# A change to a kernel

A Trainium2 kernel in raw Bass. Each change is traced through the code before it is run; then its result is given, and at the end why.

## The inputs

From the reference program:

~~~python
kernel_name = 'mk_vit_tower_d1_tok_img1024_r4_f1b3a9'
~~~

The reference program's inputs, by name, type and shape:

~~~text
x: float32 [32, 3, 96, 96]
L0_tok_W: float32 [256, 768]
L0_tok_b: float32 [256]
L0_tok_class_token: float32 [1, 1, 256]
L0_tok_pos_embedding: float32 [1, 37, 256]
L0_attn_ln1_w: float32 [256]
L0_attn_ln1_b: float32 [256]
L0_attn_q_w: float32 [256, 256]
L0_attn_q_b: float32 [256]
L0_attn_k_w: float32 [256, 256]
L0_attn_k_b: float32 [256]
L0_attn_v_w: float32 [256, 256]
L0_attn_v_b: float32 [256]
L0_attn_o_w: float32 [256, 256]
L0_attn_o_b: float32 [256]
L0_attn_ln2_w: float32 [256]
L0_attn_ln2_b: float32 [256]
L0_attn_fc_w: float32 [1024, 256]
L0_attn_fc_b: float32 [1024]
L0_attn_proj_w: float32 [256, 1024]
L0_attn_proj_b: float32 [256]
L0_ffn_gate_w: float32 [16, 256]
L0_ffn_Wg: float32 [16, 1024, 256]
L0_ffn_Wu: float32 [16, 1024, 256]
L0_ffn_Wd: float32 [16, 256, 1024]
L0_ffn_Sg: float32 [512, 256]
L0_ffn_Su: float32 [512, 256]
L0_ffn_Sd: float32 [256, 512]
~~~

## The kernel

This version passes the check below. Parts that the changes do not touch are left out, as marked.

~~~python
from contextlib import ExitStack
import numpy as np
import concourse.bass as bass
from concourse import mybir
P = 128
IMAGES, GRID, PATCH_K = 32, 36, 768
SEQ = GRID + 1
T = IMAGES * SEQ
TILES = -(-T // P)
TP = TILES * P
D = 256
KC = D // P
TKC = PATCH_K // P
H, HD = 16, 16
HH = H // 2
MLP = 1024
MC = MLP // P
# ... lines 18 to 23 stand in the diff
BASE = SEQ + 2
BITS = 30
ROUNDS = BITS // 2
# ... lines 27 to 40 left out
K_ID, K_TRI = 0, P
# ... lines 42 to 45 left out
KCOLS = K_IOTA + HC
# ... lines 47 to 50 left out
U32 = mybir.dt.uint32
# ... lines 52 to 54 left out
class Step:
    def __init__(self, i, c):
        self.i, self.c, self.par = i, c, c % 2
    @property
    def n(self):
        return self.i * 2 + self.c
    @property
    def half(self):
        return self.i + self.c // 2
    def off(self, k):
        return Step(self.i, self.c + k)
    def times(self, per, plus):
        return self.i * (2 * per) + (self.c * per + plus)
def vit_tower(nc, patches, sel, wtok, base, wqkv, bias, wo, wfc, wproj, cols, gate,
              wsh, wsd, wex, consts, out):
    with ExitStack() as ctx:
        def sb(name, shape, dt=F32):
            return ctx.enter_context(nc.sbuf_tensor(name, shape, dt))
        def sem(name):
            return ctx.enter_context(nc.semaphore(name))
# ... lines 75 to 81 stand in the diff
            return bank[(3, 2)[j % 2]] if j < EARLY else bank[(3, 2, 5, 6)[j % 4]]
        ps_sd = [bank[b][:, h * D:(h + 1) * D] for b in (4, 7, 5, 6) for h in range(2)]
        ps_gate, ps_up, ps_down = (bank[2], bank[5]), (bank[3], bank[6]), (bank[4], bank[7])
        ps_xt, ps_ot = bank[0], bank[1]
        rows = nc.dram_tensor("token_rows", (TP, ROW), F32).ap()
        parts = nc.dram_tensor("bias_parts", (len(PARTS), BIASES), BF16).ap()
        kst = sb("kst", [P, KCOLS])
        ident = kst[:, K_ID:K_ID + P]
# ... lines 90 to 128 left out
        hsh_s = sb("hsh_s", [P, TP])
# ... lines 130 to 136 left out
        yT = sb("yT", [P, KC, TP])
# ... lines 138 to 152 left out
        iota_b = sb("iota_b", [P, HC], BF16)
        cgt = sb("cgt", [P, E])
        late16, n_hot, n_dig = late[:].bitcast(BF16), TILES * 2 * HC, TILES * E * 4
        onehot = [late16[:, b * n_hot:(b + 1) * n_hot].rearrange("p (t e c) -> p t e c", e=2, c=HC) for b in range(2)]
        digits = late16[:, 2 * n_hot:2 * n_hot + n_dig].rearrange("p (t e k) -> p t e k", e=E, k=4)
        slotf = sb("slotf", [HC, E, 4])
        warm = sb("warm", [1, 2])
        slot = sb("slot", [HC, E, 2], U32)
        gel_sh = sb("gel_sh", [P, 512])
        flat3 = lambda t: t[:].rearrange("p k n -> p (k n)")
        hshT = [flat3(wtok_s)[:, 0:TP], flat3(wqkv_s)[:, 0:TP], wex_s[1][:, WGU:WGU + TP], hsh_s[:]]
        as16 = lambda t: flat3(t).bitcast(F16)
        n16 = WGU // HALVES
        def w16(par, part, piece):
            if par == 0:
                return as16((wfc_s, wproj_s)[part])[:, piece * n16:(piece + 1) * n16]
            if part == 0:
                return as16(wsh_s)[:, piece * n16:(piece + 1) * n16]
# ... lines 171 to 180 stand in the diff
            taken += n
            assert taken <= SCRATCH
            return scratch[:, taken - n:taken]
        xgT = [part(KC * C).rearrange("p (k c) -> p k c", k=KC) for _ in range(2)]
        x16 = [[part(KC * C // 2).bitcast(F16).rearrange("p (k c) -> p k c", k=KC) for _ in range(2)] for _ in range(2)]
# ... lines 186 to 192 stand in the diff
        dn_in = [sem(f"dn_in{b}") for b in range(2)]
# ... lines 194 to 199 stand in the diff
        a_stats, a_shift, a_rstd, x0_made, xh_made = sem("a_stats"), sem("a_shift"), sem("a_rstd"), sem("x0_made"), sem("xh_made")
        xh_turned, xnT_made = sem("xh_turned"), sem("xnT_made")
        qk_done, v_done, neg_made, exp_made, v_made = sem("qk_done"), sem("v_done"), sem("neg_made"), sem("exp_made"), sem("v_made")
        qk_made = sem("qk_made")
        prod_made, num_done = sem("prod_made"), sem("num_done")
        attnT_made, o_done = sem("attnT_made"), sem("o_done")
        x1_made, c_stats, c_rstd, x2_made = sem("x1_made"), sem("c_stats"), sem("c_rstd"), sem("x2_made")
        x2_turned, x2T_made = sem("x2_turned"), sem("x2T_made")
        fc_done, hid_made = sem("fc_done"), sem("hid_made")
        proj_done, hx_made, h2_made = sem("proj_done"), sem("hx_made"), sem("h2_made")
        f_stats, f_rstd, y_made = sem("f_stats"), sem("f_rstd"), sem("y_made")
        y_turned, yT_made = sem("y_turned"), sem("yT_made")
        v_passed, a_passed, p_passed = sem("v_passed"), sem("a_passed"), sem("p_passed")
        v_chain, p_chain = sem("v_chain"), sem("p_chain")
        logits_done, centred, exps_made, scores_made = sem("logits_done"), sem("centred"), sem("exps_made"), sem("scores_made")
        cmp_made, counted = sem("cmp_made"), sem("counted")
        split_made, prefixed = sem("split_made"), sem("prefixed")
        digits_made, hot_made, slots_done, slots_made = sem("digits_made"), sem("hot_made"), sem("slots_done"), sem("slots_made")
        sgu_done, sgel_made, shid_made = sem("sgu_done"), sem("sgel_made"), sem("shid_made")
        sd_done, init_made = sem("sd_done"), sem("init_made")
        slot_copied = sem("slot_copied")
        row_in = [sem(f"row_in{b}") for b in range(2)]
        whi_made, wlo_made = sem("whi_made"), sem("wlo_made")
        xhi_made, xlo_made = sem("xhi_made"), sem("xlo_made")
        x_turned, xgT_made = sem("x_turned"), sem("xgT_made")
        egu_done, egel_made, ehid_made = sem("egu_done"), sem("egel_made"), sem("ehid_made")
        down_done, eoT_made, e_turned, eo_made = sem("down_done"), sem("eoT_made"), sem("e_turned"), sem("eo_made")
        scattered, weight_made = sem("scattered"), sem("weight_made")
        FOUND_LATE = 5
        BESIDE_PAIR = (range(0, 3), range(3, 6), range(6, 8), ())
        block = ctx.enter_context(nc.Block())
        SPAN = 2 * P
# ... lines 232 to 238 stand in the diff
        QUOTA = 4
        BESIDE = [max(0, min(QUOTA, STEPS - BEFORE - r * QUOTA)) or QUOTA for r in range(ROUNDS)]
        HIDE = {r: [j for j in range(EARLY, len(SHARED)) if max(1, -(-(4 * (j - EARLY + 1) - BEFORE) // QUOTA)) == r]
                for r in range(ROUNDS)}
        @block.sync
        def _(sp):
            def load_patch(s):
                sp.dma_start(patch_s[s.par][:], patches[s.n]).then_inc(patch_in[s.par], 16)
                sp.dma_start(sel_s[s.par][:], sel[s.n]).then_inc(patch_in[s.par], 16)
            sp.dma_start(wtok_s[:], wtok).then_inc(w_in["tok"], 16)
            load_patch(Step(0, 0))
            sp.dma_start(base_s[:], base).then_inc(w_in["tok"], 16)
            sp.wait_ge(bias_made, 5)
            sp.dma_start(parts.rearrange("n (p j) -> p n j", p=P), bpart[:]).then_inc(bias_out, 16)
            load_patch(Step(0, 1))
            sp.wait_ge(ones_made, 1)
            sp.wait_ge(bias_out, 16)
            for n, q in enumerate(PARTS):
                sp.dma_start(bias_s[q:q + 1, :], parts[n:n + 1, :]).then_inc(bias_in, 16)
            sp.dma_start(wo_s[:], wo).then_inc(w_in["o"], 16)
            sp.dma_start(wfc_s[:], wfc).then_inc(w_in["fc"], 16)
            sp.dma_start(wproj_s[:], wproj).then_inc(w_in["proj"], 16)
            def load_gu(s, e):
                sp.dma_start(wex_s[s.par][:, 0:WGU], wex[e, :, 0:WGU]).then_inc(gu_in[s.par], 16)
            def load_dn(s, e):
                sp.dma_start(wex_s[s.par][:, WGU:WEX], wex[e, :, WGU:WEX]).then_inc(dn_in[s.par], 16)
            def store_y(s):
                sp.wait_ge(y_made, s.times(1, 1))
                sp.dma_start(rows[bass.ds(s.n * P, P), 0:D], y_s[s.par][:]).then_inc(y_out[s.par], 16)
            def next_patch(s):
                sp.wait_ge(tok_done, s.times(1, -1))
                load_patch(s)
            next_patch(Step(0, 2))
            sp.dma_start(gate_s[:], gate).then_inc(w_in["moe"], 16)
            sp.dma_start(wsh_s[:], wsh).then_inc(w_in["moe"], 16)
            sp.dma_start(wsd_s[:], wsd).then_inc(w_in["moe"], 16)
            next_patch(Step(0, 3))
            next_patch(Step(0, 4))
# ... lines 277 to 288 stand in the diff
            sp.wait_ge(sd_done, TILES)
            load_dn(Step(0, 1), 1)
            for t in range(0, TILES, 2):
                sp.wait_ge(init_made, t + 2)
                sp.dma_start(out[t * P:(t + 2) * P, :].rearrange("(t p) d -> p t d", p=P), h_all[:, t:t + 2, :]).then_inc(init_out, 16)
            def next_gu(s):
                sp.wait_ge(wlo_made, s.times(HALVES, -HALVES))
                load_gu(s, s.n)
            def next_dn(s):
                sp.wait_ge(down_done, s.times(1, -1))
                load_dn(s, s.n)
            next_gu(Step(0, 2))
            with sp.Fori(0, E // 2 - 2) as i:
# ... lines 302 to 308 left out
        def _(gp):
            gp.memset(bias_s[:], 0.0)
            gp.memset(nhalf[:], -0.5)
            gp.memset(minus[:], -1.0)
# ... lines 313 to 318 stand in the diff
                gp.wait_ge(p_chain, base_count(1))
                return gp.tensor_tensor(rstd[:, k:k + 1], tmp[:, k:k + 1], nhalf[:], ALU.pow)
            def shift_of(k, at):
# ... lines 322 to 325 left out
            def norm_c(s, at):
                gp.wait_ge(c_stats, s.times(1, 1))
                gp.wait_ge(x2_made, s.times(1, 0))
                inverse_root(1, mv[:, 1, 1:2], at).then_inc(p_chain, 1)
                shift_of(1, at).then_inc(c_rstd, 1)
            def norm_a(s, at):
                gp.wait_ge(a_stats, s.times(1, 1))
                gp.wait_ge(xh_made, s.times(1, 0))
                inverse_root(0, mv[:, 0, 1:2], at).then_inc(p_chain, 1)
                shift_of(0, at).then_inc(a_shift, 1)
                gp.tensor_tensor(tmp[:, 4:5], rstd[:, 0:1], rstd[:, 0:1], ALU.mult).then_inc(p_chain, 1)
                gp.wait_ge(p_chain, at(4))
                gp.tensor_tensor(tmp[:, 5:6], tmp[:, 4:5], mv[:, 0, 1:2], ALU.mult).then_inc(p_chain, 1)
                gp.wait_ge(p_chain, at(5))
                inverse_root(3, tmp[:, 5:6], lambda k: at(5 + k)).then_inc(a_rstd, 1)
            def norm_f(s, at):
                gp.wait_ge(f_stats, s.times(1, 1))
                gp.wait_ge(y_made, s.times(1, 0))
                inverse_root(2, mv[:, 2, 1:2], at).then_inc(p_chain, 1)
                shift_of(2, at).then_inc(f_rstd, 1)
            def sum_hx(s):
# ... lines 347 to 371 stand in the diff
                    gp.wait_ge(x_turned, s.times(1, -1))
                    gp.wait_ge(weight_made, s.times(2, -2))
                for k in range(2):
                    b = 2 * s.par + k
                    gp.sem_inc(p_passed, 1)
                    gp.indirect_dma_start(xg[b][:], None, rows, bass.IndirectOffsetOnAxis(slot_g[b][:], 0))\
                      .then_inc(row_in[s.par], 16)
            def scatter(s, k):
                b = 2 * s.par + k
                gp.wait_ge(eo_made, s.times(2, 1 + k))
                if not (isinstance(s.n, int) and s.n == 0):
                    gp.wait_ge(scattered, s.times(32, 0))
                gp.sem_inc(p_passed, 1)
# ... lines 385 to 394 stand in the diff
            gather(Step(0, 0), True)
            gather(Step(0, 1), True)
            gather(Step(0, 2), False)
            gp.wait_ge(init_out, 16 * TILES // 2)
            turn_rows(Step(0, 1), False)
            with gp.Fori(0, E // 2 - 2) as i:
# ... lines 401 to 406 left out
        def _(act):
# ... lines 408 to 415 left out
            def copy_h(s):
                act.wait_ge(tok_done, s.times(1, 1))
                act.activation(h_all[:, s.n, :], ps_tok[:, 0:D], ACT.Copy).then_inc(h_copied, 1)
# ... lines 419 to 421 left out
            def norm_a(s):
                act.wait_ge(a_shift, s.times(1, 1))
                norm(x_all[:, s.n, :], h_all[:, s.n, :], 0, x0_made)
            def norm_c(s):
                act.wait_ge(c_rstd, s.times(1, 1))
                norm(x2[s.par][:], x_all[:, s.n, :], 1, x2_made)
            def norm_f(s, has_older=True):
                act.wait_ge(f_rstd, s.times(1, 1))
                if has_older:
                    act.wait_ge(y_out[s.par], s.half * 16)
                norm(y_s[s.par][:], h_all[:, s.n, :], 2, y_made)
            def scale_xh(s):
                act.wait_ge(a_rstd, s.times(1, 1))
                act.wait_ge(x0_made, s.times(1, 1))
                act.sem_inc(a_passed, 1)
                act.activation(xh[s.par][:], x_all[:, s.n, :], ACT.Copy, scale=rstd[:, 3:4]).then_inc(xh_made, 1)
# ... lines 438 to 442 left out
            def turn_xn(s):
                act.wait_ge(xh_turned, s.times(1, 1))
                affine(xnT, ps_xn, COL_LN1W, COL_LN1B).then_inc(xnT_made, 1)
            def negate_qk(s):
                act.wait_ge(qk_done, s.times(1, 1))
                act.wait_ge(qk_made, s.times(1, 0))
# ... lines 449 to 455 left out
            def turn_attn(s):
                act.wait_ge(num_done, s.times(2, 2))
                act.activation(attnT[:].rearrange("p k t -> p (k t)"), ps_at, ACT.Copy).then_inc(attnT_made, 1)
            def turn_x2(s):
                act.wait_ge(x2_turned, s.times(1, 1))
                affine(x2T, ps_tr, COL_LN2W, COL_LN2B).then_inc(x2T_made, 1)
            def gelu(s):
                for g in range(2):
                    act.wait_ge(fc_done, s.times(2, g + 1))
                    for k in range(4):
                        m = 4 * g + k
                        last = act.activation(hidT[:, m, :], ps_fc[g][:, k * P:(k + 1) * P], ACT.Gelu,
                                              bias=colc[:, COL_FCB + m:COL_FCB + m + 1])
                    last.then_inc(hid_made, 1)
            def turn_y(s):
                act.wait_ge(y_turned, s.times(1, 1))
                act.activation(yT[:, :, bass.ds(s.n * P, P)], ps_y.rearrange("p (k t) -> p k t", k=KC),
                               ACT.Copy).then_inc(yT_made, 1)
            act.wait_ge(w_in["consts"], 32)
            copy_h(Step(0, 0))
            norm_a(Step(0, 0))
            scale_xh(Step(0, 0))
            copy_h(Step(0, 1))
            turn_xn(Step(0, 0))
# ... lines 480 to 482 left out
            norm_a(Step(0, 1))
            scale_xh(Step(0, 1))
            turn_xn(Step(0, 1))
            def gelu_shared(j):
                act.wait_ge(sgu_done, j + 1)
                if j >= 2:
                    act.wait_ge(shid_made, j - 1)
# ... lines 490 to 552 stand in the diff
            act.activation(score[:], score[:], ACT.Exp).then_inc(exps_made, 1)
            def split_w(s, pieces):
                for n in pieces:
# ... lines 556 to 560 left out
            for j in range(EARLY, len(SHARED)):
                gelu_shared(j)
                if j - EARLY < HALVES:
                    split_w(Step(0, 0), (j - EARLY,))
# ... lines 565 to 592 left out
            with act.Fori(0, E // 2 - 1) as i:
# ... lines 594 to 598 left out
        def _(ve):
# ... lines 600 to 612 left out
            ve.tensor_copy(iota_b[:], kst[:, K_IOTA:K_IOTA + HC]).then_inc(v_passed, 1)
# ... lines 614 to 630 left out
            def normalise(s, at):
                ve.wait_ge(v_chain, at)
                ve.tensor_tensor(qkt[:], qkt[:], rden[:].unsqueeze(2).to_broadcast([P, H, H]), ALU.mult).then_inc(v_chain, 1)
# ... lines 634 to 639 left out
            def a_moments(s, at):
                ve.wait_ge(h_copied, s.times(1, 1))
                ve.wait_ge(a_rstd, s.times(1, 0))
                moments(0, h_all[:, s.n, :], at, a_stats)
            def c_moments(s, at):
                ve.wait_ge(o_done, s.times(1, 1))
                ve.wait_ge(x0_made, s.times(1, 1))
                ve.tensor_tensor(x_all[:, s.n, :], ps_o[:, 0:D], x_all[:, s.n, :], ALU.add).then_inc(x1_made, 1)
                ve.wait_ge(x1_made, s.times(1, 1))
                ve.wait_ge(c_rstd, s.times(1, 0))
                moments(1, x_all[:, s.n, :], at, c_stats)
            def f_moments(s, at):
                ve.wait_ge(proj_done, s.times(1, 1))
                ve.wait_ge(hx_made, s.times(1, 1))
                ve.tensor_tensor(h_all[:, s.n, :], ps_proj[:, 0:D], hx[:], ALU.add).then_inc(h2_made, 1)
                ve.wait_ge(h2_made, s.times(1, 1))
                ve.wait_ge(f_rstd, s.times(1, 0))
                moments(2, h_all[:, s.n, :], at, f_stats)
            def combine(s):
                ve.wait_ge(exp_made, s.times(1, 1))
                ve.scalar_tensor_tensor(qk[s.par][:], ps_qk[:], 0.0, expo[:], ALU.max, ALU.add).then_inc(qk_made, 1)
# ... lines 661 to 734 stand in the diff
                ins.then_inc(v_chain, 1)
                ve.wait_ge(v_chain, chain)
            lg = ps_logit[:, 0:TILES * E].rearrange("p (t e) -> p t e", e=E)
# ... lines 738 to 765 left out
            for r in range(ROUNDS):
# ... lines 767 to 769 left out
                if r:
                    chain += 1
                    ve.tensor_tensor(cand[:], cand[:], gain2[:], ALU.bitwise_or).then_inc(v_chain, 1)
                if bit:
                    link(ve.tensor_scalar(step3[:], step3[:], 2, None, ALU.logical_shift_right))
                    chain += 1
                    ve.tensor_tensor(next3[:], step3[:], cand[:].unsqueeze(1).to_broadcast([P, 3, E]), ALU.bitwise_or)\
                      .then_inc(v_chain, 1)
                for j in HIDE[r]:
                    shared_hidden(j)
# ... lines 780 to 790 left out
            for k, op in enumerate((ALU.is_gt, ALU.is_equal)):
# ... lines 792 to 802 left out
            link(ve.tensor_scalar(gef[:, 1], pos[:], float(HC) - 0.5, None, ALU.is_gt))
            link(ve.tensor_scalar(gef[:, 0], pos[:], float(HC) - 0.5, None, ALU.is_lt))
            for k, col in enumerate((K_CHUNK, K_PART)):
# ... lines 806 to 809 left out
            link(ve.scalar_tensor_tensor(flat(pos_b[:]), flat(gef[:, 1]), -float(HC), flat(pos[:]), ALU.mult, ALU.add))
            iota = iota_b[:].unsqueeze(1).unsqueeze(1).to_broadcast([P, TILES, 2, HC])
            def hot(q):
                if q >= 2:
                    ve.wait_ge(slots_done, q - 1)
                a = pos_b[:, :, 2 * q:2 * q + 2].unsqueeze(3).to_broadcast([P, TILES, 2, HC])
                ve.tensor_tensor(onehot[q % 2], a, iota, ALU.is_equal).then_inc(hot_made, 1)
            def tokens(q):
                ve.wait_ge(slots_done, q + 1)
                f = slotf[:, 2 * q:2 * q + 2, :]
                ve.tensor_copy(f.rearrange("p e k -> p (e k)"), ps_slot[0:HC, 8 * q:8 * q + 8]).then_inc(slots_made, 1)
                ve.wait_ge(slots_made, q + 1)
# ... lines 822 to 831 stand in the diff
            shared_out(1)
            hot(2)
# ... lines 834 to 847 left out
            def take_weight(s):
                if not (isinstance(s.n, int) and s.n < 2):
# ... lines 850 to 865 stand in the diff
                take_weight(s)
                if not last:
                    copy_slot(s.off(2))
                for p in range(PAIRS):
# ... lines 870 to 872 left out
                    if p == 2 and nxt:
                        split_x(s.off(1))
                    if nxt:
# ... lines 876 to 882 left out
            with ve.Fori(0, (E - 3 - FOUND_LATE) // 2) as i:
# ... lines 884 to 890 left out
        def _(pe):
            def turn_two(dst, src, done):
                for k in range(KC):
                    last = pe.transpose(dst[:, k * P:(k + 1) * P], src[:, k * P:(k + 1) * P], ident)
# ... lines 895 to 897 left out
            def embed(s, part=None):
                cut = TKC // 2
                if part != 1:
                    pe.wait_ge(patch_in[s.par], s.half * 32 + 32)
                    if not (isinstance(s.n, int) and s.n == 0):
                        pe.wait_ge(h_copied, s.times(1, 0))
                    pe.matmul(ps_tok[:, 0:D], sel_s[s.par][:], base_s[:], start=True, stop=False)
                for k in range(cut if part == 1 else 0, cut if part == 0 else TKC):
                    last = pe.matmul(ps_tok[:, 0:D], patch_s[s.par][:, k, :], wtok_s[:, k, :], start=False, stop=(k == TKC - 1))
                if part != 0:
                    last.then_inc(tok_done, 1)
            def turn_xh(s):
                pe.wait_ge(xh_made, s.times(1, 1))
                if not (isinstance(s.n, int) and s.n == 0):
                    pe.wait_ge(v_made, s.times(1, 0))
                turn_two(ps_xn, xh[s.par], xh_turned)
            def project_qk(s):
                if not (isinstance(s.n, int) and s.n == 0):
                    pe.wait_ge(qk_made, s.times(1, 0))
# ... lines 917 to 926 left out
            def project_attn(s):
                pe.wait_ge(attnT_made, s.times(1, 1))
                if not (isinstance(s.n, int) and s.n == 0):
                    pe.wait_ge(x1_made, s.times(1, 0))
                add_bias(ps_o, B_O, D)
                for k in range(KC):
                    last = pe.matmul(ps_o[:, 0:D], attnT[:, k, :], wo_s[:, k, :], start=False, stop=(k == KC - 1))
                last.then_inc(o_done, 1)
            def turn_x2(s):
                pe.wait_ge(x2_made, s.times(1, 1))
                turn_two(ps_tr, x2[s.par], x2_turned)
            def mlp(s):
                pe.wait_ge(x2T_made, s.times(1, 1))
                for m in range(MC):
                    for k in range(KC):
                        last = pe.matmul(ps_fc[m // 4][:, (m % 4) * P:(m % 4 + 1) * P], wfc_s[:, k, m * P:(m + 1) * P],
                                         x2T[:, k, :], start=(k == 0), stop=(k == KC - 1))
                    if m % 4 == 3:
                        last.then_inc(fc_done, 1)
# ... lines 946 to 952 stand in the diff
                        pe.wait_ge(hid_made, s.times(2, m // 4 + 1))
                    last = pe.matmul(ps_proj[:, 0:D], hidT[:, m, :], wproj_s[:, m, :], start=False, stop=(m == MC - 1))
                last.then_inc(proj_done, 1)
            def turn_y(s):
# ... lines 957 to 963 stand in the diff
                        last = pe.matmul(ps_at[:, g * P:(g + 1) * P], prod_v[g][:, j * P:(j + 1) * P], ident,
                                         is_transpose=True, start=(j == 0), stop=(j == H - 1))
                    last.then_inc(num_done, 1)
            def shared_gate_up(j):
# ... lines 968 to 970 left out
                if j == 1:
                    pe.wait_ge(qk_made, TILES)
# ... lines 973 to 982 left out
            def logits(t):
                for k in range(KC):
                    last = pe.matmul(ps_logit[:, t * E:(t + 1) * E], yT[:, k, t * P:(t + 1) * P], gate_s[:, k, :],
                                     start=(k == 0), stop=(k == KC - 1))
                return last
            def early(*blocks):
                for j in blocks:
                    for _ in shared_gate_up(j):
                        pass
            def keep_busy(n):
                for _ in range(n):
# ... lines 994 to 997 left out
            embed(Step(0, 0))
            embed(Step(0, 1))
            pe.wait_ge(w_in["consts"], 32)
            keep_busy(4)
            turn_xh(Step(0, 0))
# ... lines 1003 to 1005 left out
            project_v(Step(0, 0))
            project_qk(Step(0, 0))
# ... lines 1008 to 1065 stand in the diff
            def shared_down(t):
                if t == 0:
                    pe.wait_ge(shid_made, len(SHARED))
# ... lines 1069 to 1076 left out
            def chain_of(parts):
                for part in parts:
                    yield from part
            filler = chain_of([shared_gate_up(j) for j in range(EARLY, len(SHARED))] + [shared_down(t) for t in range(TILES)])
            def fill(n):
                for _ in range(n):
# ... lines 1083 to 1104 left out
            def slots(q):
# ... lines 1106 to 1108 left out
                for e in (2 * q, 2 * q + 1):
                    for t in range(TILES):
                        last = pe.matmul(ps_slot[0:HC, 4 * e:4 * e + 4], onehot[q % 2][:, t, e % 2, :], digits[:, t, e, :],
# ... lines 1112 to 1114 left out
            assert left >= 12
# ... lines 1116 to 1121 left out
            slots(2)
            def turn_x(s):
                pe.wait_ge(row_in[s.par], s.half * 32 + 32)
# ... lines 1125 to 1131 stand in the diff
            fill(4)
            def gate_up(s, p):
                if p == 0:
                    pe.wait_ge(wlo_made, s.times(HALVES, HALVES))
                    pe.wait_ge(xlo_made, s.times(1, 1))
                if not (isinstance(s.n, int) and s.n == 0 and p < 2):
                    pe.wait_ge(ehid_made, s.times(PAIRS, p - 1))
                for w, dst in ((0, ps_gate), (KC, ps_up)):
                    for x in range(2):
                        m = 2 * p + x
                        products = [(k, a, b) for k in range(KC) for a, b in ((0, 0), (0, 1), (1, 0))]
                        for n, (k, a, b) in enumerate(products):
# ... lines 1144 to 1158 left out
            def turn_eo(s):
                pe.wait_ge(eoT_made, s.times(1, 1))
                if not (isinstance(s.n, int) and s.n == 0):
                    pe.wait_ge(eo_made, s.times(2, 0))
                for b in range(2):
                    for k in range(KC):
                        last = pe.transpose(ps_ot[0:HC, b * D + k * P:b * D + (k + 1) * P], eoT[:, k, b * HC:(b + 1) * HC], ident)
# ... lines 1166 to 1190 left out
            with pe.Fori(0, (E - 1 - FOUND_LATE) // 2) as i:
# ... lines 1192 to 1196 left out
def _lay_out(inp):
    f = {k: np.asarray(v) for k, v in inp.items()}
    def chunks(w):
        return np.ascontiguousarray(w.T.reshape(-1, P, w.shape[0]).transpose(1, 0, 2))
    x = f["x"].reshape(IMAGES, 3, 6, 16, 6, 16).transpose(0, 2, 4, 1, 3, 5).reshape(IMAGES, GRID, PATCH_K)
    tok = np.zeros((TP, PATCH_K), x.dtype)
    tok[:T].reshape(IMAGES, SEQ, PATCH_K)[:, 1:] = x
    a = {"patches": np.ascontiguousarray(tok.reshape(TILES, P, TKC, P).transpose(0, 3, 2, 1))}
    sel = np.zeros((BASE, TP), np.float32)
    t = np.arange(T)
# ... lines 1207 to 1210 left out
    a["base"] = np.concatenate([f["L0_tok_pos_embedding"][0], f["L0_tok_b"][None], f["L0_tok_class_token"][0]])
# ... lines 1212 to 1218 left out
    two = lambda v: v.reshape(-1, P).T
# ... lines 1220 to 1233 left out
    c[:, K_LIM:K_LIM + TILES * E] = np.where(tt * P + np.arange(P)[:, None] < T, 2.0, -1.0)
    c[:, K_IOTA:] = np.arange(HC)
    a["consts"] = c
    return {k: np.ascontiguousarray(v) for k, v in a.items()}
_ORDER = ["patches", "sel", "wtok", "base", "wqkv", "bias", "wo", "wfc", "wproj", "cols", "gate",
          "wsh", "wsd", "wex", "consts"]
def kernel(**inputs):
# ... lines 1241 to 1246 left out
    args.append(nc.dram_tensor("out_rows", (TP, D), F32, kind="ExternalOutput").ap())
    vit_tower(nc, *args)
    r = _run(nc, [{f"in_{n}": laid[n] for n in _ORDER}], core_ids=[0])
    return r.results[0]["out_rows"][:T].reshape(IMAGES, SEQ, D)
~~~

## The check

Each version is built for the chip and then run in the instruction-level simulator with its race detector on. The run must end, and the outputs must be finite and agree with the reference within bounds. A version can fail by a data race, a semaphore race, a deadlock, NaN or inf, wrong values, a read of memory that it has not written, or a refusal by the build. The simulator fills memory that was never written with NaN and refuses most reads of bytes that still belong to an earlier tile.

## Change 1, to the kernel above

~~~diff
--- before.py
+++ after.py
@@ -18,6 +18,7 @@
 E = 16
 C = int(T * 2.0 / E)
 HC = C // 2
+HR = -(-HC // 16) * 16
 SH = 512
 SC = SH // P
 ROW = D + E
@@ -75,7 +76,7 @@
         bank = [ctx.enter_context(nc.psum_tensor(f"bank{n}", [P, 512], F32)) for n in range(8)]
         ps_tok, ps_tr, ps_qk, ps_v, ps_o = bank[0], bank[1], bank[2], bank[3], bank[4]
         ps_fc, ps_proj = (bank[5], bank[6]), bank[7]
-        ps_at = bank[0][:, D:2 * D]
+        ps_at = bank[1][:, D:2 * D]
         ps_xn, ps_y = bank[3][:, D:2 * D], bank[7][:, D:2 * D]
         ps_logit, ps_count, ps_prefix, ps_slot = bank[0], bank[1], bank[0], bank[0][:, 320:320 + 4 * E]
         def ps_shared(j):
@@ -171,10 +172,11 @@
             if piece < 6:
                 return as16(wtok_s)[:, piece * n16:(piece + 1) * n16]
             return as16(wqkv_s)[:, (piece - 6) * n16:(piece - 5) * n16]
-        slot_g = [sb(f"slot_g{b}_{k}", [HC, 1], U32) for b in range(2) for k in range(2)]
-        slot_s = [sb(f"slot_s{b}_{k}", [HC, 1], U32) for b in range(2) for k in range(2)]
+        slot_g = [sb(f"slot_g{b}_{k}", [HR, 1], U32) for b in range(2) for k in range(2)]
+        slot_s = [sb(f"slot_s{b}_{k}", [HR, 1], U32) for b in range(2) for k in range(2)]
+        assert T + 2 * (HR - HC) <= TP
         weight = [sb(f"weight{b}_{k}", [HC, 1]) for b in range(2) for k in range(2)]
-        xg = [sb(f"xg{b}_{k}", [HC, ROW]) for b in range(2) for k in range(2)]
+        xg = [sb(f"xg{b}_{k}", [HR, ROW]) for b in range(2) for k in range(2)]
         taken = 0
         def part(n):
             nonlocal taken
@@ -186,7 +188,8 @@
         gel = [part(2 * C) for _ in range(2)]
         hexT = part(MC * C).rearrange("p (m c) -> p m c", m=MC)
         eoT = part(KC * C).rearrange("p (k c) -> p k c", k=KC)
-        eo = [part(D)[0:HC] for _ in range(4)]
+        eo_all = part(4 * D)[0:HR]
+        eo = [eo_all[:, n * D:(n + 1) * D] for n in range(4)]
         w_in = {n: sem(f"in_{n}") for n in ("bias", "consts", "tok", "qkv", "o", "fc", "proj", "moe")}
         patch_in = [sem(f"patch_in{b}") for b in range(2)]
         gu_in = [sem(f"gu_in{b}") for b in range(2)]
@@ -194,6 +197,7 @@
         y_out = [sem(f"y_out{b}") for b in range(2)]
         score_out = sem("score_out")
         init_out = sem("init_out")
+        spare_made, eo_cleared = sem("spare_made"), sem("eo_cleared")
         ones_made, casts_made, bias_made = sem("ones_made"), sem("casts_made"), sem("bias_made")
         bias_out, bias_in = sem("bias_out"), sem("bias_in")
         tok_done, h_copied = sem("tok_done"), sem("h_copied")
@@ -232,7 +236,7 @@
         width = lambda lo: min(SPAN, T - lo)
         rows_of = lambda t: min(P, T - t * P)
         SHARED = [(lo, m) for lo in range(0, TP, SPAN) for m in range(SC)]
-        EARLY = 9
+        EARLY = 8
         REUSE = lambda j: 2 if j < EARLY + 2 else 4
         STEPS = 4 * (len(SHARED) - EARLY)
         BEFORE = 4
@@ -277,12 +281,11 @@
             load_gu(Step(0, 0), 0)
             load_dn(Step(0, 0), 0)
             load_gu(Step(0, 1), 1)
-            with sp.Fori(0, 2) as i:
-                for c in (1, 2):
-                    next_patch(Step(i, c + 4))
-                    store_y(Step(i, c - 1))
-            next_patch(Step(0, TILES - 1))
-            for t in range(4, TILES):
+            for t in range(5, TILES):
+                next_patch(Step(0, t))
+                if t >= 7:
+                    store_y(Step(0, t - 7))
+            for t in range(TILES - 7, TILES):
                 store_y(Step(0, t))
             sp.wait_ge(scores_made, 1)
             sp.dma_start(rows[:, D:ROW].rearrange("(t p) e -> p t e", p=P), score[:]).then_inc(score_out, 16)
@@ -313,6 +316,8 @@
             gp.memset(ones_b[:], 1.0)
             gp.memset(warm[:], 0.0).then_inc(ones_made, 1)
             gp.wait_ge(ones_made, 1)
+            for n, idx in enumerate(slot_g + slot_s):
+                gp.iota(idx[:], [[0, 1]], base=T - HC + (n % 2) * (HR - HC), channel_multiplier=1).then_inc(spare_made, 1)
             def inverse_root(k, var, base_count):
                 gp.sem_inc(p_passed, 1)
                 gp.tensor_scalar(tmp[:, k:k + 1], var, EPS, None, ALU.add).then_inc(p_chain, 1)
@@ -347,25 +352,26 @@
                 gp.wait_ge(x1_made, s.times(1, 1))
                 gp.wait_ge(h2_made, s.times(1, 0))
                 gp.tensor_tensor(hx[:], h_all[:, s.n, :], x_all[:, s.n, :], ALU.add).then_inc(hx_made, 1)
-            for t in range(3):
-                norm_a(Step(0, t), lambda k, t=t: 6 * t + k)
-            def turn(s):
-                at = lambda k: s.times(12, 6 + k)
-                norm_c(s.off(-1), at)
-                sum_hx(s.off(-1))
-                norm_a(s.off(2), lambda k: at(3 + k))
-                norm_f(s.off(-1), lambda k: at(9 + k))
-            with gp.Fori(0, 3) as i:
-                turn(Step(i, 1))
-                turn(Step(i, 2))
-            turn(Step(0, 7))
-            count = 6 + 12 * 8
-            for c in (TILES - 2, TILES - 1, TILES):
-                s = Step(0, c - 1)
-                norm_c(s, lambda k: count + k)
-                sum_hx(s)
-                norm_f(s, lambda k: count + 3 + k)
-                count += 6
+            count = 0
+            def after(n):
+                nonlocal count
+                count += n
+                base = count - n
+                return lambda k: base + k
+            norm_a(Step(0, 0), after(6))
+            norm_a(Step(0, 1), after(6))
+            for t in range(TILES + 1):
+                s = Step(0, t)
+                if t + 2 < TILES:
+                    norm_a(s.off(2), after(6))
+                if t == TILES:
+                    norm_f(s.off(-2), after(3))
+                if t >= 1:
+                    norm_c(s.off(-1), after(3))
+                    sum_hx(s.off(-1))
+                if 2 <= t < TILES:
+                    norm_f(s.off(-2), after(3))
+            norm_f(Step(0, TILES - 1), after(3))
             def gather(s, first):
                 gp.wait_ge(slot_copied, s.times(2, 2))
                 if not first:
@@ -385,10 +391,12 @@
                 gp.indirect_dma_start(out, bass.IndirectOffsetOnAxis(slot_s[b][:], 0), eo[b], None,
                                       compute_op=ALU.add).then_inc(scattered, 16)
             def turn_rows(s, last):
-                scatter(s.off(-1), 0)
                 if not last:
                     gather(s.off(2), False)
-                scatter(s.off(-1), 1)
+                for k in range(2):
+                    scatter(s.off(-1), k)
+            gp.wait_ge(num_done, 2 * TILES)
+            gp.memset(eo_all, 0.0).then_inc(eo_cleared, 1)
             for b in range(2):
                 gp.wait_ge(y_out[b], 16 * TILES // 2)
             gp.wait_ge(score_out, 16)
@@ -490,63 +498,53 @@
                 n = width(SHARED[j][0])
                 act.activation(gel_sh[:, (j % 2) * SPAN:(j % 2) * SPAN + n], ps_shared(j)[:, 0:n],
                                ACT.Gelu).then_inc(sgel_made, 1)
-            def turn(s, older, prev, nxt, third, blocks=()):
-                if nxt:
+            copy_h(Step(0, 2))
+            def turn(t, blocks=()):
+                s = Step(0, t)
+                if t + 1 < TILES:
                     load_exp()
-                if prev:
+                if t >= 1:
                     turn_attn(s.off(-1))
-                if older:
-                    norm_f(s.off(-2), not isinstance(s.n, int) or s.n >= 4)
-                if nxt:
+                if t + 1 < TILES:
                     copy_v(s.off(1))
                     negate_qk(s.off(1))
                     exp_qk(s.off(1))
-                if prev:
-                    norm_c(s.off(-1))
-                if older:
-                    turn_y(s.off(-2))
+                if t + 2 < TILES:
+                    norm_a(s.off(2))
+                    scale_xh(s.off(2))
                 for j in blocks:
                     gelu_shared(j)
-                if prev:
+                if t >= 1:
+                    norm_c(s.off(-1))
                     turn_x2(s.off(-1))
-                if third:
-                    copy_h(s.off(2))
-                if prev:
+                if t + 2 < TILES:
+                    turn_xn(s.off(2))
+                if t >= 3:
+                    turn_y(s.off(-3))
+                if t + 3 < TILES:
+                    copy_h(s.off(3))
+                if t >= 1:
                     gelu(s.off(-1))
-                if third:
-                    norm_a(s.off(2))
-                    scale_xh(s.off(2))
-                    turn_xn(s.off(2))
-            turn(Step(0, 0), False, False, True, True)
-            for c in (1, 2, 3):
-                turn(Step(0, c), c > 1, True, True, True)
-            with act.Fori(0, 2) as i:
-                turn(Step(i, 4), True, True, True, True)
-                turn(Step(i, 5), True, True, True, True)
-            turn(Step(0, 8), True, True, True, False, (0,))
+                if t >= 2:
+                    norm_f(s.off(-2), t >= 4)
+            for t in range(TILES - 2):
+                turn(t)
+            turn(TILES - 2, (0,))
+            turn(TILES - 1, (1, 2))
             s9 = Step(0, TILES - 1)
-            s8 = s9.off(-1)
-            turn_attn(s8)
-            norm_f(s8.off(-1))
-            norm_c(s8)
-            gelu_shared(1)
-            turn_y(s8.off(-1))
-            gelu_shared(2)
-            turn_x2(s8)
-            gelu(s8)
+            turn_attn(s9)
+            norm_f(s9.off(-1))
             gelu_shared(3)
             gelu_shared(4)
-            turn_attn(s9)
-            norm_f(s8)
             norm_c(s9)
-            turn_y(s8)
+            turn_x2(s9)
             gelu_shared(5)
+            turn_y(s9.off(-2))
+            gelu(s9)
+            turn_y(s9.off(-1))
             gelu_shared(6)
-            turn_x2(s9)
+            norm_f(s9)
             gelu_shared(7)
-            gelu(s9)
-            norm_f(s9)
-            gelu_shared(8)
             load_exp()
             turn_y(s9)
             act.wait_ge(centred, 1)
@@ -661,74 +659,61 @@
             a_moments(Step(0, 0), lambda k: k)
             a_moments(Step(0, 1), lambda k: 1 + k)
             combine(Step(0, 0))
-            CHAIN = 10
             def shared_hidden(j):
                 lo, m = SHARED[j]
                 ve.wait_ge(sgel_made, j + 1)
                 n = width(lo)
                 ve.tensor_tensor(hshT[m][:, lo:lo + n], ps_shared(j)[:, SPAN:SPAN + n],
                                  gel_sh[:, (j % 2) * SPAN:(j % 2) * SPAN + n], ALU.mult).then_inc(shid_made, 1)
-            def turn(s, at, prev, nxt, third, blocks=()):
-                n = 0
-                def gain():
-                    nonlocal n
-                    n += 1
-                    return at(n)
-                ve.wait_ge(qk_made, s.times(1, 1))
+            chain = 2
+            def after(n):
+                nonlocal chain
+                chain += n
+                base = chain - n
+                return lambda k: base + k
+            def turn(t, blocks=()):
+                s = Step(0, t)
+                ve.wait_ge(qk_made, t + 1)
                 qk_product(s, 1)
-                product1 = gain()
-                if prev:
-                    c_moments(s.off(-1), lambda k, n=n: at(n + k))
-                    gain()
-                if prev:
-                    ve.wait_ge(num_done, s.times(2, 0))
+                product1 = after(1)(1)
+                if t >= 1:
+                    ve.wait_ge(num_done, 2 * t)
                 qk_product(s, 0)
-                product0 = gain()
+                product0 = after(1)(1)
+                if t + 2 < TILES:
+                    a_moments(s.off(2), after(1))
+                if t >= 2:
+                    f_moments(s.off(-2), after(1))
                 qk_sum(s, 1, product1)
-                gain()
+                after(1)
+                if t >= 1:
+                    c_moments(s.off(-1), after(1))
+                for j in blocks:
+                    shared_hidden(j)
                 qk_sum(s, 0, product0)
-                sum0 = gain()
-                if third:
-                    a_moments(s.off(2), lambda k, n=n: at(n + k))
-                    gain()
+                sum0 = after(1)(1)
                 ve.wait_ge(v_chain, sum0)
                 ve.tensor_reduce(den[:], qkt[:], AX, ALU.add).then_inc(v_chain, 1)
-                summed = gain()
+                summed = after(1)(1)
                 ve.wait_ge(v_chain, summed)
                 ve.reciprocal(rden[:], den[:]).then_inc(v_chain, 1)
-                inverted = gain()
-                normalise(s, inverted)
-                scaled = gain()
+                normalise(s, after(1)(1))
+                scaled = after(1)(1)
                 v_product(s, 0, scaled)
                 v_product(s, 1, scaled)
-                if nxt:
+                if t + 1 < TILES:
                     combine(s.off(1))
-                for j in blocks:
-                    shared_hidden(j)
-                if prev:
-                    f_moments(s.off(-1), lambda k, n=n: at(n + k))
-                    gain()
-                return n
-            chain = 2
-            chain += turn(Step(0, 0), lambda k: 2 + k, False, True, True)
-            assert chain == CHAIN
-            at = lambda s: lambda k: s.times(CHAIN, k)
-            with ve.Fori(0, 3) as i:
-                for c in (1, 2):
-                    turn(Step(i, c), at(Step(i, c)), True, True, True)
-            turn(Step(0, 7), at(Step(0, 7)), True, True, True)
-            chain = CHAIN * 8
-            chain += turn(Step(0, 8), lambda k: CHAIN * 8 + k, True, True, False, (0,))
-            chain += turn(Step(0, 9), lambda k, c=chain: c + k, True, False, False, (1, 2))
+            for t in range(TILES - 1):
+                turn(t)
+            turn(TILES - 1, (0, 1, 2))
             s9 = Step(0, TILES - 1)
-            shared_hidden(3)
-            shared_hidden(4)
-            c_moments(s9, lambda k: chain + k)
-            for j in (5, 6, 7):
+            f_moments(s9.off(-1), after(1))
+            c_moments(s9, after(1))
+            for j in (3, 4, 5):
                 shared_hidden(j)
-            f_moments(s9, lambda k: chain + 1 + k)
-            shared_hidden(8)
-            chain += 2
+            f_moments(s9, after(1))
+            shared_hidden(6)
+            shared_hidden(7)
             def link(ins):
                 nonlocal chain
                 chain += 1
@@ -822,10 +807,12 @@
                 link(ve.scalar_tensor_tensor(slot[:, 2 * q:2 * q + 2, :], f[:, :, 0:2], float(P), f[:, :, 2:4], ALU.mult, ALU.add))
             def copy_slot(s):
                 for k in range(2):
-                    ve.tensor_copy(slot_g[2 * s.par + k][:], slot[:, s.n, k:k + 1]).then_inc(slot_copied, 1)
+                    ve.tensor_copy(slot_g[2 * s.par + k][0:HC], slot[:, s.n, k:k + 1]).then_inc(slot_copied, 1)
             hot(0)
             hot(1)
             tokens(0)
+            ve.wait_ge(spare_made, 8)
+            ve.wait_ge(eo_cleared, 1)
             copy_slot(Step(0, 0))
             copy_slot(Step(0, 1))
             shared_out(0)
@@ -850,16 +837,16 @@
                     ve.wait_ge(eo_made, s.times(2, -2))
                 ve.wait_ge(row_in[s.par], s.half * 32 + 32)
                 for k in range(2):
-                    ve.tensor_copy(weight[2 * s.par + k][:], xg[2 * s.par + k][:, bass.ds(s.n + D, 1)]).then_inc(weight_made, 1)
+                    ve.tensor_copy(weight[2 * s.par + k][:], xg[2 * s.par + k][0:HC, bass.ds(s.n + D, 1)]).then_inc(weight_made, 1)
             def weigh(s):
                 if not (isinstance(s.n, int) and s.n < 2):
                     ve.wait_ge(scattered, s.times(32, -32))
                 for k in range(2):
-                    ve.tensor_copy(slot_s[2 * s.par + k][:], slot[:, s.n, k:k + 1])
+                    ve.tensor_copy(slot_s[2 * s.par + k][0:HC], slot[:, s.n, k:k + 1])
                 ve.wait_ge(e_turned, s.times(1, 1))
                 ve.wait_ge(weight_made, s.times(2, 2))
                 for k in range(2):
-                    ve.tensor_scalar(eo[2 * s.par + k], ps_ot[0:HC, k * D:(k + 1) * D],
+                    ve.tensor_scalar(eo[2 * s.par + k][0:HC], ps_ot[0:HC, k * D:(k + 1) * D],
                                      weight[2 * s.par + k][:], None, ALU.mult).then_inc(eo_made, 1)
             def expert(s, first, last, q=None):
                 nxt = not isinstance(s.n, int) or s.n < E - 1
@@ -946,7 +933,8 @@
             def project_mlp(s):
                 if not (isinstance(s.n, int) and s.n == 0):
                     pe.wait_ge(h2_made, s.times(1, 0))
-                    pe.wait_ge(yT_made, s.times(1, 0))
+                if s.n >= 2:
+                    pe.wait_ge(yT_made, s.n - 1)
                 add_bias(ps_proj, B_PROJ, D)
                 for m in range(MC):
                     if m % 4 == 0:
@@ -957,7 +945,6 @@
                 pe.wait_ge(y_made, s.times(1, 1))
                 turn_two(ps_y, y_s[s.par], y_turned)
             def sum_values(s):
-                pe.wait_ge(h_copied, TILES if isinstance(s.n, int) and s.n > TILES - 3 else s.times(1, 3))
                 for g in range(2):
                     pe.wait_ge(prod_made, s.times(2, g + 1))
                     for j in range(H):
@@ -1008,58 +995,53 @@
             keep_busy(10)
             turn_xh(Step(0, 1))
             keep_busy(4)
-            def turn(s, older, prev, nxt, third, blocks=()):
-                if nxt:
+            embed(Step(0, 2))
+            def turn(t, blocks=()):
+                s = Step(0, t)
+                if t >= 1:
+                    sum_values(s.off(-1))
+                if t + 1 < TILES:
                     project_v(s.off(1))
-                if prev:
+                if t >= 1:
                     project_attn(s.off(-1))
-                if nxt:
+                if t + 1 < TILES:
                     project_qk(s.off(1))
-                if third:
-                    embed(s.off(2), 0)
-                if older:
-                    turn_y(s.off(-2))
+                if t + 3 < TILES:
+                    embed(s.off(3))
                 early(*blocks)
-                if prev:
+                if t >= 1:
                     turn_x2(s.off(-1))
-                if third:
-                    embed(s.off(2), 1)
-                if prev:
+                if t + 2 < TILES:
+                    turn_xh(s.off(2))
+                if t >= 3:
+                    turn_y(s.off(-3))
+                if t >= 1:
                     mlp(s.off(-1))
                     project_mlp(s.off(-1))
-                sum_values(s)
-                if third:
-                    turn_xh(s.off(2))
-            turn(Step(0, 0), False, False, True, True)
+            turn(0)
             pe.wait_ge(w_in["o"], 16)
             pe.wait_ge(w_in["fc"], 16)
             pe.wait_ge(w_in["proj"], 16)
-            turn(Step(0, 1), False, True, True, True)
-            with pe.Fori(0, 3) as i:
-                turn(Step(i, 2), True, True, True, True)
-                turn(Step(i, 3), True, True, True, True)
+            for t in range(1, TILES - 2):
+                turn(t)
             pe.wait_ge(w_in["moe"], 48)
-            turn(Step(0, 8), True, True, True, False, (0,))
+            turn(TILES - 2, (0,))
+            turn(TILES - 1, (1, 2))
             s9 = Step(0, TILES - 1)
-            s8 = s9.off(-1)
-            project_attn(s8)
-            early(1, 2)
-            turn_y(s8.off(-1))
-            turn_x2(s8)
-            mlp(s8)
-            project_mlp(s8)
             sum_values(s9)
+            project_attn(s9)
             early(3, 4)
-            project_attn(s9)
-            turn_y(s8)
-            early(5, 6)
             turn_x2(s9)
-            early(7)
+            early(5)
+            turn_y(s9.off(-2))
             mlp(s9)
             project_mlp(s9)
-            early(8)
-            for t in range(TILES - 1):
+            turn_y(s9.off(-1))
+            early(6, 7)
+            for t in range(TILES - 2):
                 logits(t)
+            pe.wait_ge(yT_made, TILES - 1)
+            logits(TILES - 2)
             turn_y(s9)
             pe.wait_ge(yT_made, TILES)
             logits(TILES - 1).then_inc(logits_done, 1)
@@ -1125,7 +1107,7 @@
                 for b in range(2):
                     for k in range(KC):
                         last = pe.transpose(ps_xt[:, k * C + b * HC:k * C + (b + 1) * HC],
-                                            xg[2 * s.par + b][:, k * P:(k + 1) * P], ident[0:HC, 0:HC])
+                                            xg[2 * s.par + b][0:HC, k * P:(k + 1) * P], ident[0:HC, 0:HC])
                 last.then_inc(x_turned, 1)
             pe.wait_ge(slots_made, E // 2 - FOUND_LATE)
             turn_x(Step(0, 0))
~~~

### Trace

1. Hunks in order.
 - `HR`: T=1184, TILES=10, TP=1280, C=148, HC=74, HR=80.
 - `ps_at` moves from bank 0 to bank 1, columns D:2D.
 - `slot_g`, `slot_s` and `xg` grow to 80 partitions; `eo` becomes slices of one `eo_all`.
 - New semaphores `spare_made` and `eo_cleared`.
 - `EARLY` goes from 9 to 8: SHARED has 20 blocks, STEPS=48.
 - sync: patch loads and y stores are unrolled.
 - gpsimd: iota into the eight index tiles, a new norm order, both scatters after the gather, memset of `eo_all`.
 - ScalarE, VectorE and TensorE: loops unrolled, with `turn_y` of tile t-3, `f_moments` of t-2 and `norm_f` of t-2; new tails.
 - `project_mlp` waits `yT_made` at s.n-1; `sum_values` loses its `h_copied` wait.

2. Padded rows. `base=T - HC + (n % 2) * (HR - HC)` with multiplier 1 gives partitions 74..79 the values 1184..1189 for k=0 and 1190..1195 for k=1. All lie below 1280 and are distinct within a DMA. `ve.wait_ge(spare_made, 8)` precedes the first `copy_slot`, which overwrites only `[0:HC]`. The gather then waits `slot_copied`. The spare rows of `rows` are filled by the y stores and the score store. The scattered spare rows of `eo` are zero, since `eo_all` is memset and `weigh` writes `[0:HC]`; the `eo_cleared` wait orders that write. What else aliases `scratch` is in left-out lines.

3. Bank 1 is now shared by `ps_tr` and `ps_at`. Can PE write `ps_at` while ScalarE reads `ps_tr`? At t=5, `sum_values(4)` follows `mlp(3)`, which waited `x2T_made` 4, so the read is over. Can `turn_x2(4)` write while `turn_attn(4)` reads? `turn_x2(4)` waits `x2_made` 5, and ScalarE issues `norm_c(4)` after `turn_attn(4)`; `project_attn(4)` also waited `attnT_made` 5. Bank 1 closes, and the removed `h_copied` wait guarded bank 0, which `ps_at` left.

4. Bank 3 holds `ps_v` and `ps_xn`. `turn_xh(t+2)` waits `v_made` t+2, satisfied by `copy_v(t+1)` of the same ScalarE turn. For t=0 that is 2, after `copy_v(1)`. Closed.

5. Counts on gpsimd: two `norm_a` calls give 12, then `after(6)`, `after(3)` and `after(3)` are taken in issue order. At t=10 the order is `norm_f(8)`, `norm_c(9)`, `sum_hx(9)`, then `norm_f(9)`. VectorE's tail has `f_moments(8)`, `c_moments(9)`, `f_moments(9)`, the same order. `sum_hx(9)` waits `h2_made` 9, from `f_moments(8)`. No cycle there.

6. Early blocks. PE `early(2)` needs block 0 consumed: `shared_hidden(0)` follows `c_moments(8)`, whose `o_done` 9 comes before `early(1, 2)`. ScalarE's `gelu_shared(1)` and `(2)` precede `norm_c(8)`, and PE's `turn_x2(8)` follows those blocks. `early(3, 4)` needs `shid_made` 2 and 3, supplied by VectorE turn 9. `early(5)` needs 4, supplied after `c_moments(9)`. `early(6, 7)` needs 5 and 6, supplied by `shared_hidden(4)` and `(5)` before `f_moments(9)`. Nothing locks.

7. sync: `next_patch(7)` needs `tok_done` 6, from `embed(5)` in turn 2; `store_y(0)` follows. `norm_f(4)` waits `y_out[0]` 32, reached by `store_y(2)` after `next_patch(9)`, whose `tok_done` 8 comes from PE turn 4. `norm_f(4)` sits in ScalarE turn 6. Closed.

8. Bank 7 holds `ps_proj` (0:D) and `ps_y` (D:2D). First direction: does `project_mlp(s)` write while ScalarE reads `ps_y`? PE at t=5 issues `turn_y(2)` and then `project_mlp(4)`, which waits `yT_made` 3. That read is finished.

9. Other direction: does `turn_y` write bank 7 while VectorE reads `ps_proj`? In the loop, at t=5, `turn_y(2)` comes after `project_mlp(3)`, read by `f_moments(3)` in VectorE turn 5. `turn_y(2)` follows `turn_x2(4)`, which waits `x2_made` 5. That descends from `c_stats` 5, from `c_moments(4)`, issued after `f_moments(3)` in the turn. `f_moments` itself waits `h2_made`, so the PSUM read is complete. Closed in the loop. In the tail `turn_y(7)` follows `turn_x2(9)`, and `f_moments(8)` precedes `c_moments(9)`. Closed too.

10. The remaining tail call is different:
 `mlp(s9)`
 `project_mlp(s9)`
 `turn_y(s9.off(-1))`
 `turn_y(8)` waits only `y_made` 9, supplied by `norm_f(8)`. ScalarE ran that before `gelu_shared(3)`, long before `project_mlp(9)` could finish. PE therefore proceeds straight from the last `ps_proj` matmul to two transposes into bank 7. VectorE's `f_moments(9)` is released by that matmul: `ve.wait_ge(proj_done, s.times(1, 1))` is 10, then it reads `ps_proj[:, 0:D]`, bank 7, all 128 partitions.

11. Does any wait order that read before the transposes? `h2_made` 10 is waited nowhere on PE before `turn_y(8)`. `early(6, 7)` comes after it. `yT_made` 8 inside `project_mlp(9)` covers tile 7's read only. VectorE cannot have read already, since `proj_done` 10 comes from the preceding matmul. So a TensorE write and a VectorE read of one bank and the same quadrants are unordered on every schedule, and close in time on the natural one: `shared_hidden(5)` depends on `gelu_shared(5)`, which ScalarE runs before `gelu(9)`, so VectorE is normally already waiting at `proj_done` 10. ScalarE's `turn_y(8)` read of `ps_y` is likewise unordered with that VectorE read.

12. Disjoint columns do not help: the Trainium skill's PSUM page states that two engines on one bank × quadrant collide even at different addresses, and that the chip does not arbitrate. The removed tail issued `turn_y(s8)` only with `project_mlp(s8)` as the latest writer. There `y_made` 9 itself descended from `f_moments(8)`, so the order was implied; moving `turn_y(8)` behind tile 9's projection lost it.

13. Remaining: `logits(0..7)` are covered by `yT_made` 8 inside `project_mlp(9)`, and `logits(8)` waits 9. Shared blocks from 8 on use banks 3, 2, 5, 6 with `REUSE` 2 for j<10 and 4 afterwards: j=12 reuses j=8's bank, j=13 that of j=9. Consistent. `turn_y(9)` is safe through `y_made` 10.

14. The padding, the counters and the order of waits hold in the printed lines. The one fault found is bank 7 at the end of the tower: `turn_y(8)` writes beside the `f_moments(9)` read with nothing ordering them. The forecast is a PSUM bank conflict, reported as a data race. The residual chance of passing is that the detector compares only overlapping bytes.

Verdict before the run: it fails with a data race (chance of passing: 20 in 100).

### Result

The version failed with a data race.

~~~text
PsumBankConflict: PSUM bank conflict (core 0): DVE READ(bank7) and the earlier PE WRITE(bank7) both use PSUM bank 7, partitions 0-31, and nothing orders them: the earlier instruction is PE instruction #848 and engine DVE is only synchronized with PE instructions through #846.
Prior Instruction I-3931 :  PE Matmult out=[dt.float32@bank7_set+384:[[512, 128], [1, 128]]] in=[dt.float32@kst_set:[[810, 128], [1, 128]], dt.float32@y_s0_set+128:[[256, 128], [1, 128]]] start_tensor_calc=True stop_tensor_calc=True is_transpose=True tile_size=(128, 128) tile_position=(0, 0)  update:S[y_turned]++1
Current Instruction I-1942 : DVE TensorTensor wait:S[hx_made]>=10 out=[dt.float32@h_all_set+2304:[[2560, 128], [1, 256]]] in=[dt.float32@bank7_set:[[512, 128], [1, 256]], dt.float32@hx_set:[[256, 128], [1, 256]]] op=AluOpType.add  update:S[h2_made]++1
~~~

## Trying a fix

Steps 10 and 11 found this. PE #848 is the second `turn_y(8)` transpose into bank 7; DVE's read in `f_moments(9)` knows PE only through #846, `project_mlp(9)`'s last matmul. PE must wait for `h2_made` 10 first, which also orders ScalarE's later `ps_y` read.

~~~diff
--- before.py
+++ after.py
@@ -1037,4 +1037,5 @@
             mlp(s9)
             project_mlp(s9)
+            pe.wait_ge(h2_made, TILES)
             turn_y(s9.off(-1))
             early(6, 7)
~~~

`h2_made` 10 completes only after the `ps_proj` read, so both transposes follow it. The wait locks nothing: `f_moments(9)` needs `proj_done` 10, already issued, `hx_made` 10 from `sum_hx(9)`, and `shared_hidden(5)`, whose `early(5)` and `gelu_shared(5)` come earlier. No increment is added. The residual risk is a later fault hidden behind this stop, in the padded scatters or where `eo_all` aliases left-out lines. Chance of passing: 77 in 100.

The patched version passed the check.

The run confirms that `pe.wait_ge(h2_made, TILES)` removes the refusal and that the tail still ends; the patched version was not run on a chip. The patch cures the fault, since the transposes of tile 8 now follow the read. It also holds `early(6, 7)` behind the same wait. By the printed lines, the wait and `turn_y(8)` could instead follow `early(6, 7)`; most of `shared_gate_up` is left out, and no run tested that.

## Why change 1 failed

The deciding rule is the PSUM page's: two engines in one bank × quadrant at the same time collide even at disjoint columns, without arbitration. Before the change, `turn_y(s8)` came ahead of tile 9's projection, so the `y_made` that it waited for already implied the last `ps_proj` read. By that page a chip raises `PSUM_COLLISION` where the accesses overlap, and the read mostly gets wrong data (not run).

The trace in hindsight. Steps 10, 11 and 12 decided the case, and they hold.

The second overlap in step 11, ScalarE's `turn_y(8)` read of `ps_y` against the same VectorE read, was unordered in the failing code too, though the message does not report it. In the patched version that ScalarE read waits for `y_turned` 9, which now comes after `h2_made` 10, so it is ordered as well.

The doubt in step 14 is settled: the detector compares bank and partitions, not only overlapping bytes. Step 2 left the scratch aliasing open because it rests on left-out lines; the patched version keeps that layout and was not refused for it.

To carry over. When instructions are reordered and two PSUM tensors share a bank and a quadrant, check for each two accesses to it by different engines, two reads included, that a wait or a chain of waits orders them, because an order implied by the old sequence may be gone.
